# A change to a kernel

A Trainium2 kernel in Tile. Each change is traced through the code before it is run; then its result is given, and at the end why.

## The inputs

From the reference program:

~~~python
kernel_name = 'mk_conv_preact_d2_conv_nchw32_f4a4f8'
def setup_inputs(seed: int = 0):
    np.random.seed(seed)
    _w = jnp.asarray
    def _rec_inputs():
        import jax
        import jax.numpy as jnp
        _gk = jax.random.key(seed)
        x = 0.007807 + 0.1251 * jax.random.normal(jax.random.fold_in(_gk, 1), (32, 32, 128, 128), jnp.float32)
        return x
    x = _rec_inputs()
    def _L0_conv_setup():
        import jax, jax.numpy as jnp
        import numpy as np
        NUM_ITER = 5
        B_S, C, N_C = (32, 32, 128)
        key = jax.random.key(seed)
        X = jax.random.normal(key, (B_S, C, N_C, N_C), dtype=jnp.float32)
        A = jnp.einsum('bcij,bckj->bcik', X, X) / N_C
        A = A + 0.001 * jnp.eye(N_C, dtype=jnp.float32)
        return {'A': A}
    _L0_conv_all = _L0_conv_setup()
    _L0_conv_in = {k: v for k, v in _L0_conv_all.items() if k in ()}
    del _L0_conv_all
    def _L1_conv_setup():
        import jax, jax.numpy as jnp
        import numpy as np
        M1 = 32
        M2 = 32
        key = jax.random.key(seed)
        k1, k2, k3 = jax.random.split(key, 3)
        in_ch, out_ch = (32, 32)
        scale = 1.0 / (in_ch * out_ch)
        x = jax.random.normal(k1, (8, in_ch, 256, 256), dtype=jnp.float32)
        weights1 = scale * jax.random.uniform(k2, (in_ch, out_ch, M1, M2), dtype=jnp.float32)
        weights2 = scale * jax.random.uniform(k3, (in_ch, out_ch, M1, M2), dtype=jnp.float32)
        return {'x': x, 'weights1': weights1, 'weights2': weights2}
    _L1_conv_all = _L1_conv_setup()
    _L1_conv_in = {k: v for k, v in _L1_conv_all.items() if k in ('weights1', 'weights2', )}
    del _L1_conv_all
    return {
        "x": x,
        "L1_conv_weights1": _L1_conv_in["weights1"],
        "L1_conv_weights2": _L1_conv_in["weights2"],
    }
~~~

## The kernel

This version passes the check below.

~~~python
from contextlib import ExitStack
import concourse.bass as bass
import concourse.tile as tile
from concourse import mybir
from concourse.masks import make_identity
from concourse._compat import with_exitstack
F32 = mybir.dt.float32
AF = mybir.ActivationFunctionType
ALU = mybir.AluOpType
AX = mybir.AxisListType
PSUM = bass.MemoryType.PSUM
DRAM = bass.MemoryType.DRAM
P = 128
B = 32
C = 32
G = 16
LANES, LESS = 9, 5
FAR, NEAR = 27 / 9, 25 / 5
GROUPS = (20, 7, 3, 2)
QA = 3 + 12 ** (1 / 3)
QR = 2 * QA - 9
QD = 39 / QA
MS = 1 / QR
EYE = QD * MS * MS
QF = EYE / (36 / 16)
EYE_V = 3 * MS
EYE_Q = 36 / 39 * MS
QS = 16 / 39 * MS
TURNED = QS / MS
FIRST = GROUPS[0] - 1
MORE = FIRST * 8 + 6
NB = 8
EPS = 1e-5
K = 64
KK = 16
L = 32
T_FW = slice(0, 64)
T_FH = slice(64, 192)
T_IH = slice(192, 320)
T_IW = slice(320, 576)
T_COLS = 576
class InOrder:
    def __init__(self, tc):
        self.tensor, self.vector, self.scalar, self.gpsimd, self.sync = (
            Engine(tc, getattr(tc.nc, n)) for n in ("tensor", "vector", "scalar", "gpsimd", "sync")
        )
class Engine:
    def __init__(self, tc, engine):
        self.tc, self.engine = tc, engine
    def __getattr__(self, name):
        issue = getattr(self.engine, name)
        def issued(*args, **kw):
            return self.tc.keep_in_program_order(issue(*args, **kw))
        return issued
@with_exitstack
def conv_preact_kernel(
    ctx: ExitStack,
    tc: tile.TileContext,
    x: bass.AP,
    xt_in: bass.AP,
    xs_in: bass.AP,
    wk: bass.AP,
    table: bass.AP,
    out: bass.AP,
):
    nc = InOrder(tc)
    const = ctx.enter_context(tc.tile_pool(name="const", bufs=1))
    dram = ctx.enter_context(tc.tile_pool(name="dram", bufs=1, space=DRAM))
    tab = const.tile([P, T_COLS], F32, name="tab")
    nc.sync.dma_start(out=tab, in_=table)
    ident = const.tile([P, P], F32, name="ident")
    make_identity(tc.nc, ident)
    eye1 = const.tile([P, 1, P], F32, name="eye")
    nc.vector.tensor_scalar_mul(eye1[:, 0, :], ident, EYE)
    eye = eye1.to_broadcast([P, 4, P])
    eyes = []
    for n, f in (("v", EYE_V), ("q", EYE_Q), ("p", EYE_V * TURNED)):
        e = const.tile([P, 1, P], F32, name=f"eye_{n}")
        nc.vector.tensor_scalar_mul(e[:, 0, :], ident, f)
        eyes.append(e.to_broadcast([P, 4, P]))
    eye_v, eye_q, eye_p = eyes
    avg_mean = const.tile([P, P], F32, name="avg_mean")
    nc.vector.memset(avg_mean, -1.0 / 512)
    avg_v = const.tile([P, 1], F32, name="avg_v")
    nc.vector.memset(avg_v, 0.5 / (P * P))
    avg_0 = const.tile([P, 1], F32, name="avg_0")
    nc.vector.memset(avg_0, -P * P / 256)
    mid = [dram.tile([P, C, P], F32, name=f"mid{b}", tag=f"mid{b}") for b in range(B)]
    xs, od = [], []
    for i, n in enumerate(GROUPS):
        few = n <= NB
        shape = [KK // 2, P, n, 64] if few else [KK, P, B, 32]
        if i == len(GROUPS) - 1:
            od.append(dram.tile([4, KK, 16 * n, 64], F32, name=f"od{i}", tag=f"od{i}"))
            continue
        xs.append(dram.tile(shape, F32, name=f"xs{i}", tag=f"xs{i}"))
        shape = [KK, 4, 32, 8 * C] if few else [KK, 4, B, L * C]
        od.append(dram.tile(shape, F32, name=f"od{i}", tag=f"od{i}"))
    where = [(i, b) for i, n in enumerate(GROUPS) for b in range(n)]
    stp = ctx.enter_context(tc.tile_pool(name="stp", bufs=4))
    up = ctx.enter_context(tc.tile_pool(name="up", bufs=1))
    sp = ctx.enter_context(tc.tile_pool(name="sp", bufs=1))
    small = ctx.enter_context(tc.tile_pool(name="small", bufs=1))
    sets = ctx.enter_context(tc.tile_pool(name="sets", bufs=1))
    ps8 = ctx.enter_context(tc.tile_pool(name="ps8", bufs=8, space=PSUM))
    first = ExitStack()
    early = first.enter_context(tc.tile_pool(name="early", bufs=1, side="right"))
    modes = inv = None
    diags, plain = [], []
    def change():
        nonlocal modes, inv, early
        first.close()
        early = None
        modes = ctx.enter_context(tc.tile_pool(name="modes", bufs=1, side="right"))
        inv = ctx.enter_context(tc.tile_pool(name="inv", bufs=1, side="right"))
        for i in range(2):
            diags.append(modes.tile([P, 2048], F32, name=f"diag{i}"))
            plain.append(modes.tile([P, 1024], F32, name=f"plain{i}"))
    tail = False
    def page(name):
        return modes.tile([P, 1024], F32, tag="page", name=name, bufs=3)
    def bank():
        return ps8.tile([P, 4, P], F32, tag="ps", name="ps")
    def warm(n):
        ps = bank()
        for _ in range(n):
            nc.tensor.matmul(ps, ident, tab[:, 0:512], start=True, stop=True)
    def root(v, n, s):
        s0 = small.tile([P, n], F32, tag="root_0", name="root_0")
        nc.scalar.activation(s0, v, AF.Sqrt)
        yield
        q = small.tile([P, n], F32, tag="root_1", name="root_1")
        nc.vector.reciprocal(q, s0)
        nc.vector.tensor_mul(q, q, v)
        nc.vector.tensor_tensor(q, q, s0, ALU.add)
        nc.vector.tensor_scalar_mul(s, q, 0.5)
    def moments(st, ms, tag):
        n = st.shape[1]
        f = st.rearrange("p g (e t) -> p g e t", t=3)
        nc.vector.tensor_reduce(ms, f[:, :, :, 1], AX.X, ALU.add)
        yield from pause
        pm = bank()[:, 0, 0:n]
        nc.tensor.matmul(pm, avg_mean, ms, start=True, stop=True)
        nm = small.tile([P, n], F32, tag=f"{tag}_nm", name=f"{tag}_nm", bufs=2)
        nc.vector.tensor_scalar_mul(nm, pm, 2.0)
        d = small.tile([P, n, 2], F32, tag=f"{tag}_d", name=f"{tag}_d")
        nc.vector.tensor_tensor(
            d, f[:, :, :, 1], nm[:, :, None].to_broadcast([P, n, 2]), ALU.add
        )
        nc.vector.tensor_mul(d, d, d)
        nc.vector.scalar_tensor_tensor(d, d, 128.0, f[:, :, :, 2], ALU.mult, ALU.add)
        return nm, d
    pause = (None, None)
    def kept(issued):
        return issued
    def prep(bs, made):
        n = len(bs)
        nc_, ng = n * C, n * G
        first_b = bs[0]
        st = small.tile([P, ng, 6], F32, tag="a_st", name=f"a_st{first_b}", bufs=2)
        tiles = []
        parts = [(b, i) for b in bs for i in range(C // 4)]
        ahead = 3 if first_b else 8
        def load(k):
            b, i = parts[k]
            if first_b or i < 4:
                t = stp.tile([P, 2, 2 * P], F32, tag="xs", name=f"xs{b}_{i}")
            else:
                t = four("turn", True).rearrange("p (j c) x -> p j (c x)", j=2)
            src = xs_in[b, :, 2 * i : 2 * i + 2].rearrange("p g h c -> p g (h c)")
            kept(nc.scalar.dma_start(out=t, in_=src))
            tiles.append(t)
        for k in range(ahead):
            load(k)
        yield
        for k in range(len(parts)):
            for j in range(2):
                nc.vector.bn_stats(st[:, 2 * k + j, :], tiles[k][:, j, :])
            yield
            if k + ahead < len(parts):
                load(k + ahead)
        ms = small.tile([P, ng], F32, tag="a_ms", name=f"a_ms{first_b}")
        nm, d = yield from moments(st, ms, "a")
        yield from pause
        pq = bank()[:, 0, 0:nc_]
        nc.tensor.matmul(pq, avg_mean, d.rearrange("p g c -> p (g c)"), start=True, stop=True)
        if not first_b:
            warm(5)
        v = small.tile([P, nc_ + ng], F32, tag="a_v", name=f"a_v{first_b}")
        nc.vector.tensor_scalar_mul(v[:, 0:nc_], pq, -512 / (P * P))
        yield
        vg = small.tile([P, ng], F32, tag="a_vg", name=f"a_vg{first_b}")
        nc.vector.tensor_reduce(
            vg, v[:, 0:nc_].rearrange("p (g c) -> p g c", c=2), AX.X, ALU.add
        )
        nc.vector.tensor_scalar(v[:, nc_:], vg, 0.5, EPS, ALU.mult, ALU.add)
        yield
        s = small.tile([P, nc_ + ng], F32, tag="a_r_s", name=f"a_r_s{first_b}", bufs=2)
        yield from root(v, nc_ + ng, s)
        iv = small.tile([P, nc_ + ng], F32, tag="a_inv", name=f"a_inv{first_b}")
        nc.vector.reciprocal(iv, s)
        yield
        sc = small.tile([P, nc_], F32, tag="a_sc", name=f"a_sc{first_b}", bufs=2)
        nc.vector.tensor_scalar_mul(sc, iv[:, 0:nc_], MS / P)
        off = small.tile([P, ng, 2], F32, tag="a_off", name=f"a_off{first_b}", bufs=2)
        nc.vector.tensor_tensor(
            off,
            sc.rearrange("p (g c) -> p g c", c=2),
            nm[:, :, None].to_broadcast([P, ng, 2]),
            ALU.mult,
        )
        off = off.rearrange("p g c -> p (g c)")
        sn = small.tile([P, nc_], F32, tag="a_t_s", name=f"a_t_s{first_b}", bufs=3)
        for k, b in enumerate(bs):
            g, c = slice(k * G, k * G + G), slice(k * C, k * C + C)
            made[b] = (nm[:, g], sc[:, c], off[:, c], sn[:, c])
        yield
        nn = small.tile([P, ng, 2], F32, tag="a_d", name=f"a_n{first_b}")
        nc.vector.tensor_tensor(
            nn,
            s[:, 0:nc_].rearrange("p (g c) -> p g c", c=2),
            iv[:, nc_:, None].to_broadcast([P, ng, 2]),
            ALU.mult,
        )
        nn = nn.rearrange("p g c -> p (g c)")
        for far in sorted({is_far(b) for b in bs}):
            of = [k for k, b in enumerate(bs) if is_far(b) == far]
            c = slice(of[0] * C, of[-1] * C + C)
            f = EYE_Q * QS if far else EYE * QF
            nc.vector.tensor_scalar_mul(nn[:, c], nn[:, c], P * (1.5 / f) ** 2)
        yield
        yield from root(nn, nc_, sn)
        yield
    rooms = dict(b=(4, 6), xt=(10, 5), x=(3, 2), r=(4, 0), v=(3, 2), w=(3, 2), q=(4, 2))
    rooms.update(my=(4, 3), mb=(2, 4), t=(3, 2), y4=(2, 2), turn=(0, 4))
    turns = dict.fromkeys(rooms, 0)
    def four(tag, more):
        n, m = rooms[tag]
        shape = [P, 4, 2, P] if tag == "my" else [P, 4, P]
        if more:
            turns[tag] += 1
            if turns[tag] % (n + m) >= n:
                return early.tile(shape, F32, tag=tag + "_early", name=tag, bufs=m)
        return sets.tile(shape, F32, tag=tag, name=tag, bufs=n)
    def taken(ps, tag, more, f=1.0):
        t = four(tag, more)
        if f == 1.0:
            nc.scalar.copy(t, ps)
        else:
            nc.scalar.mul(t, ps, f)
        return t
    def plus(ps, f, t, tag, more):
        s = four(tag, more)
        nc.vector.scalar_tensor_tensor(s, ps, f, t, ALU.mult, ALU.add)
        return s
    def blocks(t):
        return t.rearrange("p c x -> p (c x)").rearrange("p (a c j) -> p a c j", a=4, c=4)
    def minus(eye, m, t):
        nc.gpsimd.tensor_tensor(t, eye, m, ALU.subtract)
        return t
    def products(lhsT, rhs):
        ps = bank()
        for j in range(4):
            nc.tensor.matmul(ps[:, j, :], lhsT[:, j], rhs[:, j], start=True, stop=True)
        return ps
    def transposed(t):
        ps = bank()
        for j in range(4):
            nc.tensor.transpose(ps[:, j, :], t[:, j, :], ident)
        return ps
    def is_far(b):
        return 0 < b < FIRST
    def has_more(b, g):
        return b * (C // 4) + g < MORE
    raw = {}
    def fetch(b, g):
        queue = nc.sync if is_far(b) else nc.scalar
        xt, t = four("xt", has_more(b, g)), four("b", has_more(b, g))
        kept(queue.dma_start(out=t, in_=x[b, :, 4 * g : 4 * g + 4, :]))
        kept(queue.dma_start(out=xt, in_=xt_in[b, :, 4 * g : 4 * g + 4, :]))
        raw[b, g] = xt, t
    norms = []
    def staged(b, g, nm, sc, off, sn):
        m = four("x", has_more(b, g))
        xt, mb = raw.pop((b, g))
        def on_scalar(t, x, offset, scale, c):
            c = slice(c, c + 1)
            kept(
                nc.scalar.activation(t, x, AF.Identity, bias=offset[:, c], scale=scale[:, c])
            )
        for j in range(4):
            c = 4 * g + j
            if j < 2 or not is_far(b):
                kept(
                    nc.gpsimd.tensor_scalar(
                        m[:, j, :],
                        xt[:, j, :],
                        nm[:, c // 2 : c // 2 + 1],
                        sc[:, c : c + 1],
                        ALU.add,
                        ALU.mult,
                    )
                )
            else:
                on_scalar(m[:, j, :], xt[:, j, :], off, sc, c)
            on_scalar(mb[:, j, :], mb[:, j, :], off, sc, c)
            yield
        v = minus(eye_v, mb, four("v", True)) if is_far(b) else None
        ready.append((xt, m, mb, v))
        yield
    def near_quartic(m, mb, more):
        v = plus(m, -QA * MS, products(mb, m), "v", more)
        yield
        r = four("r", more)
        nc.gpsimd.tensor_tensor(r, mb, eye, ALU.add)
        yield
        w = plus(transposed(v), 1.0, r, "w", more)
        yield from rest
        q = plus(products(v, w), QF / (16 * MS**4), eye, "q", more)
        yield from rest
        return q
    def turned(ps, more):
        t = four("turn", more)
        nc.vector.transpose(blocks(t), ps.rearrange("p c (i b) -> p b c i", b=4))
        return t
    def away(t):
        held = dram.tile([P, 512], F32, name="turn", tag="turn", bufs=12)
        kept(nc.sync.dma_start(out=held, in_=t.rearrange("p c x -> p (c x)")))
        return held
    def back(held, tag, more):
        t = four(tag, more)
        src = held.rearrange("(a i) (b x) -> (i b) a x", a=4, b=4)
        into = t.rearrange("p c x -> p (c x)").rearrange("p (a x) -> p a x", a=4)
        kept(nc.sync.dma_start(out=into, in_=src))
        return t
    def by_rows(t):
        return blocks(t).rearrange("p a c j -> p c a j")
    def far_quartic(m, mb, v, f, later, more):
        ps = products(m, mb)
        held = away(turned(ps, more))
        if later:
            yield
        nc.vector.scalar_tensor_tensor(v, ps, 1 / (9 * MS), v, ALU.mult, ALU.add)
        if not later:
            yield
        minus(eye_q, m, m)
        yield
        w = back(held, "w", more)
        yield
        yield from rest
        q = plus(products(v, by_rows(w)), 9 / (39 * MS**2 * f**2), m, "q", more)
        yield from rest
        return q
    rest = (None, None)
    def newton(g, sn, xt, m, mb, v, far, more):
        qf, et, eye_t = (QS, EYE_Q, eye_q) if far else (QF, EYE, eye)
        if far:
            q = yield from far_quartic(m, mb, v, 1.0, False, more)
        else:
            q = yield from near_quartic(m, mb, more)
        my = four("my", more)
        y = my[:, :, 0, :]
        nc.scalar.mul(y, products(q, mb if far else m), 1 / (MS * qf))
        yield from rest
        m = my[:, :, 1, :]
        ps = products(y, q) if far else products(q, y)
        if far:
            held = away(turned(ps, more))
            yield
            nc.scalar.mul(m, ps, MS / qf)
            yield
            mb = back(held, "mb", more)
            yield from rest
            yield from rest
            v = four("r", more)
            form = "p c (a j) -> p c a j"
            minus(eye_p.rearrange(form, a=4), by_rows(mb), v.rearrange(form, a=4))
            q = yield from far_quartic(m, by_rows(mb), v, TURNED, True, more)
            w, y4 = four("t", more), four("y4", more)
            nc.scalar.mul(w, products(q, by_rows(mb)), 1 / (MS * qf * TURNED))
            ps = products(q, y)
            for j in range(4):
                c = 4 * g + j
                nc.scalar.mul(y4[:, j, :], ps[:, j, :], sn[:, c : c + 1])
        else:
            nc.scalar.mul(m, ps, MS / qf)
            yield from rest
            mb = taken(transposed(m), "mb", more)
            yield from rest
            q = yield from near_quartic(m, mb, more)
            both = [bank().rearrange("p (j k) x -> p j k x", k=2) for _ in range(2)]
            for j in range(4):
                nc.tensor.matmul(both[j // 2][:, j % 2], q[:, j], my[:, j], start=True, stop=True)
            w, y4 = four("t", more), four("y4", more)
            for h in range(2):
                nc.scalar.mul(w[:, 2 * h : 2 * h + 2, :], both[h][:, :, 1, :], 1 / (MS * qf))
            for j in range(4):
                c = 4 * g + j
                nc.scalar.mul(y4[:, j, :], both[j // 2][:, j % 2, 0, :], sn[:, c : c + 1])
        yield from rest
        t = plus(products(w, q), -0.5 * et / (1.5 * qf), eye_t, "t", more)
        yield from rest
        ps = products(y4, t) if far else products(t, y4)
        nc.vector.tensor_tensor(xt, ps, xt, ALU.add)
        if not todo and lanes.count(None) == LANES - 1:
            warm(2)
        yield
    folds = {}
    settled = []
    def settle(b, g, st, xt):
        kept(nc.sync.dma_start(out=mid[b][:, 4 * g : 4 * g + 4, :], in_=xt))
        if g % 2 == 0:
            folds[b, g // 2] = sets.tile([P, 8, P], F32, tag="fold", name=f"fold{b}_{g}", bufs=3)
        f = folds[b, g // 2][:, 4 * (g % 2) : 4 * (g % 2) + 4, :]
        for half, op in enumerate((ALU.add, ALU.subtract)):
            nc.gpsimd.tensor_tensor(
                f[:, :, 64 * half : 64 * half + 64], xt[:, :, 0:64], xt[:, :, 64:128], op
            )
        for j in range(2):
            at = 8 * (g // 2 % 2) + 4 * (g // 4) + 2 * (g % 2) + j
            nc.vector.bn_stats(
                st[:, at, :], xt[:, 2 * j : 2 * j + 2, :].rearrange("p c h -> p (c h)")
            )
        settled.append(rounds)
        yield
    def forward(b, q, u):
        yield
        fs = [folds.pop((b, 2 * q + i)) for i in range(2)]
        ps = bank()
        out = ps.rearrange("p j x -> p (j x)").rearrange("p (c h) -> p c h", h=64)
        cos, sin = (slice(T_FW.start + 32 * i, T_FW.start + 32 * i + 32) for i in range(2))
        for i in (1, 0):
            rows = slice(64 * i + 32, 64 * i + 64)
            kept(
                nc.tensor.matmul(
                    out[rows, :, 1:64], tab[:, sin], fs[i][:, :, 65:128], start=True, stop=True
                )
            )
            rows = slice(64 * i, 64 * i + 32)
            kept(
                nc.tensor.matmul(out[rows], tab[:, cos], fs[i][:, :, 0:64], start=True, stop=True)
            )
        for i in (1, 0):
            rows = slice(64 * i + 32, 64 * i + 64)
            kept(
                nc.tensor.matmul(
                    out[rows, :, 0], tab[:, cos], fs[i][:, :, 64], start=True, stop=True
                )
            )
        nc.vector.transpose(
            u[:, q].rearrange("p c a l -> p (c a l)"), ps.rearrange("p j x -> p (j x)")
        )
        yield
    scales = {}
    def summed(b, st):
        mq = small.tile([P, 2, G], F32, tag="b_mq", name=f"b_mq{b}")
        _, d = yield from moments(st, mq[:, 0, :], "b")
        yield
        nc.vector.tensor_reduce(mq[:, 1, :], d, AX.X, ALU.add)
        wide = small.tile([P, 2, G, 2], F32, tag="b_wide", name=f"b_wide{b}")
        nc.vector.tensor_copy(wide, mq[:, :, :, None].to_broadcast([P, 2, G, 2]))
        wide = wide.rearrange("p k g c -> p k (g c)")
        yield from pause
        pv = bank()[:, 0, :]
        for i in range(4):
            rows = slice(C * i, C * i + C)
            nc.tensor.matmul(pv[rows, 0:1], wide[:, 1, :], avg_v, start=True, stop=True)
        nc.tensor.matmul(pv[0:C, 1:2], wide[:, 0, :], avg_0, start=True, stop=True)
        v = small.tile([P, 2], F32, tag="b_v", name=f"b_v{b}")
        nc.vector.tensor_scalar(v[:, 0:1], pv[:, 0:1], 1.0, EPS, ALU.mult, ALU.add)
        nc.vector.tensor_copy(v[0:C, 1:2], pv[0:C, 1:2])
        yield
        s = small.tile([P, 3], F32, tag="b_r", name=f"b_r{b}")
        nc.scalar.activation(s[:, 0:1], v[:, 0:1], AF.Sqrt)
        yield
        nc.vector.reciprocal(s[:, 1:2], s[:, 0:1])
        nc.vector.tensor_scalar(
            s[:, 2:3], v[:, 0:1], s[:, 1:2], s[:, 1:2], ALU.mult, ALU.mult
        )
        nc.vector.tensor_scalar(s[:, 2:3], s[:, 2:3], -0.5, 1.5, ALU.mult, ALU.add)
        r = small.tile([P, 1], F32, tag="b_inv", name=f"b_inv{b}")
        nc.vector.tensor_mul(r, s[:, 1:2], s[:, 2:3])
        scales[b] = v, r
        yield
    def spectrum(b, u):
        uv = u.rearrange("p q c a (t e l) -> p a e t (q c) l", e=2, l=4)
        ps = [bank() for _ in range(2)]
        for a in range(2):
            for i in range(2):
                for e in range(2):
                    rows = slice(64 * i, 64 * i + 64)
                    nc.tensor.matmul(
                        ps[i][64 * e : 64 * e + 64, 0:2, :],
                        tab[rows, T_FH.start + a * K : T_FH.start + (a + 1) * K],
                        uv[rows, a, e],
                        start=(a == 0),
                        stop=(a == 1),
                    )
        z = sp.tile([P, 4, P], F32, tag="sp", name="z", bufs=2)
        for i in range(2):
            nc.scalar.copy(
                z.rearrange("p t (l i c) -> p t l i c", i=2, c=G)[:, :, :, i, :],
                ps[i].rearrange("p a x -> p (a x)")[:, 0:256].rearrange(
                    "p (t c l) -> p t l c", c=G, l=4
                ),
            )
        yield
        v, r = scales.pop(b)
        ps = transposed(z)
        spec = sp.tile([P, 4, P], F32, tag="sp", name=f"spec{b}", bufs=2)
        spec = spec.rearrange("p a x -> p (a x)").rearrange("p (k q t) -> p k q t", q=4, t=8)
        nc.scalar.activation(
            spec.rearrange("p k q t -> p t (k q)"),
            ps.rearrange("p t (e k) -> p (t e) k", e=2),
            AF.Identity,
            scale=r,
        )
        yield
        nc.vector.scalar_tensor_tensor(
            spec[0:C, 0, 0, 0:1], v[0:C, 1:2], r[0:C], spec[0:C, 0, 0, 0:1], ALU.mult, ALU.add
        )
        yield
        i, j = where[b]
        if i == len(xs):
            for e, t in enumerate(diags):
                for l4 in range(4):
                    rows = slice(32 * l4, 32 * l4 + 32)
                    copy = nc.scalar.copy if l4 % 2 else nc.vector.tensor_copy
                    copy(
                        t.rearrange("p (m b l f) -> p m b l f", b=2, l=4, f=4)[rows, :, j, l4, :],
                        spec[rows, 8 * e : 8 * e + 8].rearrange("p k q (h f) -> p (k q h) f", f=4),
                    )
            if tail:
                warm(2)
            yield
            return
        kept(
            nc.sync.dma_start(
                out=xs[i][:, :, j, :].rearrange("k p m -> p k m"),
                in_=spec.rearrange("p (k e) q t -> p k (e q t)", e=KK // xs[i].shape[0]),
            )
        )
        yield
    def wide_products(i):
        n = GROUPS[i]
        wts = [t.rearrange("p (l q t o) -> p l q t o", l=4, q=4, t=4) for t in diags]
        xks = [t.rearrange("p (b m) -> p b m", b=B) for t in plain]
        def load(step):
            kk, h = divmod(step, 2)
            for l4 in range(4):
                rows = slice(32 * l4, 32 * l4 + 32)
                kept(nc.sync.dma_start(out=wts[h][rows, l4], in_=wk[kk, rows, h]))
            if not h:
                kept(nc.sync.dma_start(out=xks[kk % 2][:, 0:n, :], in_=xs[i][kk, :, 0:n, :]))
        def store(kk, om):
            kept(
                nc.sync.dma_start(
                    out=od[i][kk].rearrange("q b x -> (q b) x"),
                    in_=om,
                )
            )
        for t in diags + plain:
            nc.gpsimd.memset(t, 0.0)
        load(0)
        load(1)
        done = None
        for step in range(2 * KK):
            yield
            kk, h = divmod(step, 2)
            wt, xk = wts[h], xks[kk % 2]
            if not h:
                om = page(f"om{i}_{kk}")
            pm = bank()
            for t in range(4):
                for q in range(4):
                    nc.tensor.matmul(
                        pm[32 * q : 32 * q + 32, t, :],
                        xk[:, :, 8 * q + 4 * h + t],
                        wt[:, :, q, t, :],
                        start=True,
                        stop=True,
                    )
            nc.scalar.copy(
                om.rearrange("p (o l) -> p o l", l=L)[:, :, 16 * h : 16 * h + 16],
                pm.rearrange("p t (l o) -> p o (t l)", l=4),
            )
            if done and not h:
                store(*done)
            if h:
                done = kk, om
            if step + 2 < 2 * KK:
                load(step + 2)
        store(*done)
        yield
    def small_products(i):
        n = GROUPS[i]
        parts = [slice(32 * q, 32 * q + 4 * n) for q in range(4)] if n < NB else [slice(0, P)]
        size = 4 * n * 64
        xks = [
            t[:, size * j : size * j + size].rearrange("p (b m) -> p b m", m=64)
            for t in diags
            for j in range(2048 // size)
        ]
        wts = [t.rearrange("p (e q t o) -> p e q t o", e=2, q=4, t=4) for t in plain]
        def load_weights(kk):
            kept(nc.sync.dma_start(out=wts[kk % len(wts)], in_=wk[kk]))
        def load_spectra(k2):
            for l4 in range(4):
                rows = slice(32 * l4, 32 * l4 + 32)
                kept(
                    nc.sync.dma_start(
                        out=xks[k2 % len(xks)][rows, n * l4 : n * l4 + n, :],
                        in_=xs[i][k2, rows, 0:n, :],
                    )
                )
        def store(k2, om):
            for rows in parts:
                kept(
                    nc.sync.dma_start(
                        out=od[i][2 * k2 : 2 * k2 + 2].rearrange("e q b x -> (q b) e x")[rows],
                        in_=om.rearrange("p (e x) -> p e x", e=2)[rows],
                    )
                )
        for t in diags:
            nc.gpsimd.memset(t, 0.0)
        for kk in range(2):
            load_weights(kk)
        for k2 in range(len(xks)):
            load_spectra(k2)
        done = None
        for kk in range(KK):
            yield
            if kk % 2:
                yield
            k2, e = divmod(kk, 2)
            wt, xk = wts[kk % len(wts)], xks[k2 % len(xks)]
            if not e:
                pm = bank()
            for t in range(8):
                for q in range(4):
                    nc.tensor.matmul(
                        pm[32 * q : 32 * q + 4 * n, 2 * e + t // 4, 32 * (t % 4) : 32 * (t % 4) + 32],
                        xk[:, :, 32 * e + 8 * q + t],
                        wt[:, t // 4, q, t % 4, :],
                        start=True,
                        stop=True,
                    )
            if kk + len(wts) < KK:
                load_weights(kk + len(wts))
            if done and not e:
                store(*done)
            if e:
                om = page(f"om{i}_{k2}")[:, 0:512]
                for j, rows in enumerate(parts):
                    copy = nc.vector.tensor_copy if j % 2 else nc.scalar.copy
                    copy(om[rows], pm.rearrange("p a x -> p (a x)")[rows])
                done = k2, om
                if k2 + len(xks) < KK // 2:
                    load_spectra(k2 + len(xks))
        store(*done)
        if i == len(GROUPS) - 2:
            for t in diags:
                nc.gpsimd.memset(t, 0.0)
            for kk in range(2):
                load_weights(kk)
        yield
    def last_products(i):
        for e in range(2):
            load_input(B - GROUPS[i], e)
        for kk in range(KK):
            if kk % 4 == 0:
                yield
                om = page(f"om{i}_{kk}").rearrange("p (f s o) -> p s f o", f=4, s=8)
            if kk % 2 == 0:
                pm = bank()
            for h in range(2):
                if kk < 2:
                    wt = plain[kk][:, 512 * h : 512 * h + 512].rearrange("p (q x) -> p q x", q=4)
                else:
                    wt = late_wts[2 * kk - 4 + h]
                for q in range(4):
                    m = 8 * (kk % 8) + 2 * q + h
                    nc.tensor.matmul(
                        pm[32 * q : 32 * q + 32, 2 * (kk % 2) + h, :],
                        diags[kk // 8][:, 32 * m : 32 * m + 32],
                        wt[:, q, :],
                        start=True,
                        stop=True,
                    )
            if kk % 2:
                half = kk % 4 // 2
                copy = nc.vector.tensor_copy if half else nc.scalar.copy
                copy(
                    om[:, 4 * half : 4 * half + 4], pm.rearrange("p s (f o) -> p s f o", f=4)
                )
            if kk % 4 == 3:
                for f in range(4):
                    queue = nc.scalar if f % 2 else nc.sync
                    kept(
                        queue.dma_start(
                            out=od[i][f, kk - 3 : kk + 1].rearrange("k r x -> r k x"),
                            in_=om[f::4, :, f, :].rearrange("p (k h) o -> p k (h o)", h=2),
                        )
                    )
        warm(9)
        yield
    def weights():
        kinds = [("b", 2)] * 3 + [("x", 2), ("b", 4), ("x", 4), ("x", 10)]
        kinds += [("my", 11)] * 2 + [("r", 12)] * 3 + [("mb", 15)] * 2 + [("v", 15)] * 2
        kinds += [("w", 16)] * 2 + [("my", 16), ("r", 17), ("v", 18)] + [("q", 19)] * 3
        first = B * C // 4 - 10
        spare = []
        for half in range(4, 2 * KK):
            while not spare:
                if kinds and kinds[0][1] <= len(steps_of_last):
                    t = four(kinds.pop(0)[0], False)
                elif len(settled) > first and settled[first] < rounds - 4:
                    t = four("xt", False)
                    first += 1
                else:
                    yield
                    continue
                spare.extend([t] if len(t.shape) == 3 else [t[:, :, k, :] for k in range(2)])
            t = spare.pop(0)
            late_wts.append(t)
            kept(
                nc.sync.dma_start(
                    out=t, in_=wk[half // 2, :, half % 2].rearrange("p q t o -> p q (t o)")
                )
            )
            yield
    obs = {}
    yts = {}
    def load_products(b):
        if b < B and b not in obs:
            g, n = where[b]
            few = GROUPS[g] <= NB
            ob = page(f"or{b}") if few else inv.tile([P, 1024], F32, tag="ob", name=f"ob{b}", bufs=2)
            if g == len(GROUPS) - 1:
                pass
            elif few:
                src, dst = od[g][:, :, n : 4 * GROUPS[g] : GROUPS[g], :].rearrange("k q l x -> (k q) l x"), "p (l x) -> p l x"
            else:
                src, dst = od[g][:, :, n, :].rearrange("k q x -> (k q) x"), "p (l x) -> p (l x)"
            if g == len(GROUPS) - 1:
                src = od[g].rearrange("f k (q b l) x -> b f k q (l x)", q=4, l=4)[n]
                src, dst = src.rearrange("f k q x -> (k q) f x"), "p (l x) -> p l x"
            for e in range(2):
                kept(nc.sync.dma_start(out=ob[64 * e : 64 * e + 64].rearrange(dst, l=4), in_=src))
            obs[b] = ob
    def load_input(b, e):
        if b >= B or (b, e) in yts:
            return
        yts[b, e] = []
        for i in range(2):
            o = 16 * e + 8 * i
            turn = len(yts) + i
            if len(settled) == B * C // 4 and not folds and turn % 3 == 2:
                y = sets.tile([P, 8, P], F32, tag="fold", name=f"yt{b}_{o}", bufs=3)
            else:
                y = inv.tile([P, 8, P], F32, tag="yt", name=f"yt{b}_{o}", bufs=6)
            kept(nc.sync.dma_start(out=y, in_=mid[b][:, o : o + 8, :]))
            yts[b, e].append(y)
    stores = []
    def store():
        while stores:
            b, o, y = stores.pop(0)
            kept((nc.scalar if tail else nc.sync).dma_start(out=out[b, :, o : o + 8, :], in_=y))
    sums = []
    holding = []
    def unfold():
        while sums:
            b, o, y, d = sums.pop(0)
            engine = nc.vector if tail and o % 16 else nc.gpsimd
            for half, op in enumerate((ALU.subtract, ALU.add)):
                yh = y[:, :, 64 * half : 64 * half + 64]
                engine.tensor_tensor(yh, yh, d, op)
            stores.append((b, o, y))
    placed = {}
    def place(b):
        if GROUPS[where[b][0]] > NB:
            placed[b] = obs[b]
            return
        ob = placed[b] = inv.tile([P, 1024], F32, tag="ob", name=f"ob{b}", bufs=2)
        if where[b][0] == len(GROUPS) - 1:
            for h, copy in enumerate((nc.scalar.copy, nc.vector.tensor_copy)):
                copy(
                    ob.rearrange("p (o h f l) -> p h o f l", h=2, f=4, l=4)[:, h],
                    obs[b].rearrange("p (f l h o) -> p h o f l", f=4, l=4, h=2)[:, h],
                )
        else:
            nc.scalar.copy(
                ob.rearrange("p (o t l) -> p o t l", t=8, l=4),
                obs[b].rearrange("p (l t o) -> p o t l", l=4, t=8),
            )
    def inverse(b):
        more = where[b][1] < GROUPS[where[b][0]] - 1
        if b not in placed:
            load_products(b)
            if tail and more:
                load_products(b + 1)
            load_input(b, 0)
            yield
            place(b)
            if not tail:
                yield
        ob = placed.pop(b).rearrange("p (e j m) -> p e j m", e=2, j=4)
        if more:
            load_products(b + 1)
        pg = [bank() for _ in range(2)]
        for j in range(4):
            for e in range(2):
                rows = slice(64 * e, 64 * e + 64)
                nc.tensor.matmul(
                    pg[e][:, j, :], ob[rows, e, j, :], tab[rows, T_IH], start=True, stop=True
                )
        gts = []
        for e in range(2):
            gts.append(inv.tile([P, 4, P], F32, tag="gt", name=f"gt{b}_{e}", bufs=3))
            nc.scalar.copy(gts[e], pg[e])
        if tail and more:
            place(b + 1)
        store()
        load_input(b, 1)
        unfold()
        yield
        for e in range(2):
            store()
            py = [bank().rearrange("p j x -> p (j x)") for _ in range(4)]
            py = [p.rearrange("p (c x) -> p c x", c=4) for p in py]
            cos, sin = (slice(T_IW.start + P * i, T_IW.start + P * i + P) for i in range(2))
            for table, h in ((cos, slice(0, 65)), (sin, slice(65, 128))):
                for i in range(4):
                    rows = slice(32 * i, 32 * i + 32)
                    nc.tensor.matmul(
                        py[i][:, :, h],
                        tab[rows, table],
                        gts[e][rows, :, h],
                        start=True,
                        stop=True,
                    )
            d = page(f"d{b}_{e}").rearrange("p (c h) -> p c h", h=64)
            for i in range(2):
                for j in range(2):
                    n = 2 * (1 - i) + j
                    nc.scalar.copy(d[:, 4 * n : 4 * n + 4, :], py[n][:, :, 64:128])
                for j in range(2):
                    y = yts[b, e][i][:, 4 * j : 4 * j + 4, :]
                    y = y.rearrange("p c (s h) -> p c s h", s=2)
                    half = py[2 * i + j][:, :, None, 0:64].to_broadcast([P, 4, 2, 64])
                    nc.vector.tensor_tensor(y, half, y, ALU.add)
                unfold()
                sums.append((b, 16 * e + 8 * i, yts[b, e][i], d[:, 8 * i : 8 * i + 8, :]))
                if not i:
                    holding.append(b)
                    yield
                    holding.pop()
                    store()
            if e and more:
                load_input(b + 1, 0)
                if b + 1 not in placed:
                    place(b + 1)
            yield
        if not more:
            unfold()
            yield
            store()
    made = {}
    preps = []
    posts = []
    specs = []
    prods = []
    backs = []
    def step(queue):
        while queue and next(queue[0], queue) is queue:
            queue.pop(0)
    late_wts = []
    steps_of_last = []
    loads = []
    rounds = 0
    lanes = [None] * LANES
    due = 0
    todo = [(b, g) for b in range(B) for g in range(C // 4)]
    fetches = list(todo)
    stages = list(todo)
    ready = []
    ended = {}
    def stage():
        b, g = stages.pop(0)
        if g == 0:
            while b not in made:
                step(preps)
        while coming and (b, g) >= coming[0][0]:
            preps.append(prep(coming.pop(0)[1], made))
        norms.append(staged(b, g, *made[b]))
        if fetches:
            fetch(*fetches.pop(0))
    def end(b, g, xt):
        if g == 0:
            u = up.tile([P, 2, 8, 2, L], F32, tag="u", name=f"u{b}")
            st = small.tile([P, G, 6], F32, tag="b_st", name=f"b_st{b}", bufs=2)
            ended[b] = (u, st)
        u, st = ended[b]
        posts.append(settle(b, g, st, xt))
        if g == C // 4 - 1:
            posts.append(then(summed(b, st)))
        if g % 4 == 3:
            posts.append(forward(b, g // 4, u))
        if g == C // 4 - 1:
            posts.append(last(b, u))
    def then(following):
        specs.append(following)
        return
        yield
    def last(b, u):
        specs.append(spectrum(b, u))
        i, n = where[b]
        if n == GROUPS[i] - 1:
            specs.append(follow(i))
        return
        yield
    def follow(i):
        if i == len(GROUPS) - 1:
            prods.append(last_products(i))
        else:
            prods.append((small_products if GROUPS[i] <= NB else wide_products)(i))
        backs.append(finish(prods))
        for b in range(B):
            if where[b][0] == i:
                backs.append(inverse(b))
        yield
    def finish(queue):
        while queue:
            yield
    preps.append(prep([0], made))
    step(preps)
    coming = [((0, 0), [1])] + [((b - 2, 4 if b < FIRST else 2), [b, b + 1]) for b in range(2, B, 2)]
    fetch(*fetches.pop(0))
    stage()
    fetch(*fetches.pop(0))
    while todo or any(lanes) or posts or specs or prods or backs:
        tail = not todo and not any(lanes)
        if early and len(settled) >= MORE:
            change()
        for i in range(LANES):
            step(norms)
            step(loads)
            far = todo and is_far(todo[0][0])
            under_way = [is_far(lane[0]) for lane in lanes if lane]
            room = far or under_way.count(False) + 0.6 * under_way.count(True) < LESS
            if lanes[i] is None and todo and room and rounds >= due:
                due = max(due, rounds - 1) + (FAR if far else NEAR)
                while norms:
                    step(norms)
                b, g = todo.pop(0)
                xt = ready[0][0]
                lanes[i] = (b, g, xt, newton(g, made[b][3], *ready.pop(0), far, has_more(b, g)))
                if stages:
                    stage()
                if not todo:
                    loads.append(weights())
            if lanes[i] is not None:
                b, g, xt, steps = lanes[i]
                if (b, g) == (B - 1, C // 4 - 1):
                    steps_of_last.append(rounds)
                if next(steps, lanes) is lanes:
                    lanes[i] = None
                    end(b, g, xt)
            if i == 1 and (early or rounds % 2):
                step(preps)
            if i == 2 or tail:
                step(specs)
            if i == 3 or tail:
                step(posts)
            turn = rounds % 10 in (0, 3, 7)
            if i == 0 and not turn or tail:
                step(prods)
            if i == 0 and (turn or holding) or tail and not (posts or specs):
                step(backs)
        rounds += 1
def _order():
    import numpy as np
    return np.concatenate([np.arange(65), np.arange(127, 64, -1)])
def _table():
    import numpy as np
    k = np.concatenate([np.arange(32), np.arange(96, 128)]).reshape(4, KK).T.reshape(K)
    n = _order()
    row = 2 * np.pi * (np.outer(n, k) % P) / P
    col = 2 * np.pi * (np.outer(n, np.arange(L)) % P) / P
    t = np.zeros((P, T_COLS))
    t[:, T_FW] = np.concatenate([np.cos(col), np.sin(col)], 1)
    half = np.concatenate([np.cos(row), -np.sin(row)], 1)[0:64]
    half[0] = np.concatenate([k % 2 == 0, k % 2 == 1])
    half = half.reshape(2, 32, 2, K).transpose(2, 1, 0, 3).reshape(64, P)
    t[:, T_FH] = np.tile(half, (2, 1))
    half = np.concatenate([np.cos(row)[0:64], np.sin(row)[0:64]])
    half[0], half[64] = k % 2 == 0, -(k % 2)
    t[:, T_IH] = np.tile(half.T, (2, 1))
    t[:, T_IW] = np.tile(np.concatenate([np.cos(col).T, np.sin(col).T], 1) / (P * P), (4, 1))
    return t.astype(np.float32)
_OUT = (B, P, C, P)
def kernel(**inputs):
    import numpy as np
    import concourse.bacc as bacc
    from concourse.bass_utils import run_bass_kernel_spmd
    nc = bacc.Bacc("TRN2", target_bir_lowering=False, num_devices=1)
    order = _order()
    x = np.asarray(inputs["x"])[:, :, order][..., order]
    w = np.stack([np.asarray(inputs[f"L1_conv_weights{i}"]) for i in (1, 2)])
    w = w.reshape(2, 2, 2, 8, 2, 4, 4, 2, KK, 2, 4, 4)
    w = w.transpose(8, 11, 2, 1, 3, 9, 0, 7, 10, 4, 6, 5)
    arrays = {
        "in_x": np.ascontiguousarray(x.transpose(0, 2, 1, 3)),
        "in_xs": np.ascontiguousarray(
            x.transpose(0, 3, 1, 2).reshape(B, P, G, 2, P).transpose(0, 1, 2, 4, 3)
        ),
        "in_xt": np.ascontiguousarray(x.transpose(0, 3, 1, 2)),
        "in_wk": np.ascontiguousarray(w).reshape(KK, P, 2, 4, 4, C),
        "in_table": _table(),
    }
    aps = {
        n: nc.dram_tensor(n, a.shape, mybir.dt.from_np(a.dtype), kind="ExternalInput").ap()
        for n, a in arrays.items()
    }
    args = [aps[f"in_{n}"] for n in ("x", "xt", "xs", "wk", "table")]
    args.append(nc.dram_tensor("out", _OUT, F32, kind="ExternalOutput").ap())
    with tile.TileContext(nc) as tc:
        conv_preact_kernel(tc, *args)
    r = run_bass_kernel_spmd(nc, [arrays], core_ids=[0])
    out = np.empty((B, C, P, P), np.float32)
    out[:, :, order[:, None], order[None, :]] = r.results[0]["out"].transpose(0, 2, 3, 1)
    return out
~~~

## The check

Each version is built for the chip and then run in the instruction-level simulator with its race detector on. The run must end, and the outputs must be finite and agree with the reference within bounds. A version can fail by a data race, a semaphore race, a deadlock, NaN or inf, wrong values, a read of memory that it has not written, or a refusal by the build. The simulator fills memory that was never written with NaN and refuses most reads of bytes that still belong to an earlier tile. Tile gives a tile its slot at its first write; tiles of one tag take their slots in the order in which the code first writes them, while other ready work may be reordered; a deadlock over slots is found when the kernel is built. The race detector takes semaphore waits and drains, with what follows from them, as order. Queue order serves between TensorE's matmuls and transposes, except in the row-tile case below; on another engine it does not order a compute instruction's write after an earlier compute instruction's read, whatever the distance. It also counts as data races, when nothing orders them, two engines on one PSUM bank and 32-partition quadrant, reads included; two matmuls from different row tiles of one tiling mode into one bank and quadrant; and two Pool instructions in which different Q7 cores both read or both write the same 16 partitions, the cores being counted from each operand's start partition. A wait on an engine's compute instruction covers its earlier compute instructions. Most reads of SBUF or PSUM bytes last written under another tensor's name are refused, padding included.

## Change 1, to the kernel above

~~~diff
--- before.py
+++ after.py
@@ -97,7 +97,7 @@
         shape = [KK, 4, 32, 8 * C] if few else [KK, 4, B, L * C]
         od.append(dram.tile(shape, F32, name=f"od{i}", tag=f"od{i}"))
     where = [(i, b) for i, n in enumerate(GROUPS) for b in range(n)]
-    stp = ctx.enter_context(tc.tile_pool(name="stp", bufs=4))
+    stp = ctx.enter_context(tc.tile_pool(name="stp", bufs=6))
     up = ctx.enter_context(tc.tile_pool(name="up", bufs=1))
     sp = ctx.enter_context(tc.tile_pool(name="sp", bufs=1))
     small = ctx.enter_context(tc.tile_pool(name="small", bufs=1))
@@ -160,7 +160,7 @@
         st = small.tile([P, ng, 6], F32, tag="a_st", name=f"a_st{first_b}", bufs=2)
         tiles = []
         parts = [(b, i) for b in bs for i in range(C // 4)]
-        ahead = 3 if first_b else 8
+        ahead = 5 if first_b else 8
         def load(k):
             b, i = parts[k]
             if first_b or i < 4:
@@ -231,7 +231,7 @@
         yield
         yield from root(nn, nc_, sn)
         yield
-    rooms = dict(b=(4, 6), xt=(10, 5), x=(3, 2), r=(4, 0), v=(3, 2), w=(3, 2), q=(4, 2))
+    rooms = dict(b=(4, 6), xt=(10, 4), x=(3, 2), r=(3, 0), v=(3, 2), w=(3, 2), q=(3, 3))
     rooms.update(my=(4, 3), mb=(2, 4), t=(3, 2), y4=(2, 2), turn=(0, 4))
     turns = dict.fromkeys(rooms, 0)
     def four(tag, more):
@@ -274,7 +274,7 @@
         return b * (C // 4) + g < MORE
     raw = {}
     def fetch(b, g):
-        queue = nc.sync if is_far(b) else nc.scalar
+        queue = nc.sync if b else nc.scalar
         xt, t = four("xt", has_more(b, g)), four("b", has_more(b, g))
         kept(queue.dma_start(out=t, in_=x[b, :, 4 * g : 4 * g + 4, :]))
         kept(queue.dma_start(out=xt, in_=xt_in[b, :, 4 * g : 4 * g + 4, :]))
@@ -309,10 +309,10 @@
         ready.append((xt, m, mb, v))
         yield
     def near_quartic(m, mb, more):
-        v = plus(m, -QA * MS, products(mb, m), "v", more)
-        yield
         r = four("r", more)
         nc.gpsimd.tensor_tensor(r, mb, eye, ALU.add)
+        v = plus(m, -QA * MS, products(mb, m), "v", more)
+        yield
         yield
         w = plus(transposed(v), 1.0, r, "w", more)
         yield from rest
@@ -707,7 +707,7 @@
     def weights():
         kinds = [("b", 2)] * 3 + [("x", 2), ("b", 4), ("x", 4), ("x", 10)]
         kinds += [("my", 11)] * 2 + [("r", 12)] * 3 + [("mb", 15)] * 2 + [("v", 15)] * 2
-        kinds += [("w", 16)] * 2 + [("my", 16), ("r", 17), ("v", 18)] + [("q", 19)] * 3
+        kinds += [("w", 16)] * 2 + [("my", 16), ("y4", 19), ("v", 18)] + [("q", 19)] * 2 + [("q", 21)]
         first = B * C // 4 - 10
         spare = []
         for half in range(4, 2 * KK):
~~~

### Trace

1. Diff, in order.
 - `stp` goes from 4 to 6 bufs. Its tile is [P, 2, 256] F32, 2048 B per partition.
 - `ahead` goes from 3 to 5 for later preps.
 - `rooms`: `xt` early 5→4, `r` 4→3 in `sets`, `q` (4,2)→(3,3).
 - `fetch` uses the sync queue for every b except 0.
 - `near_quartic` allocates and writes `r` before `v`, followed by two bare yields.
 - `weights()` has `("r", 17)` replaced by `("y4", 19)`, and the third `q` moved to threshold 21.

2. Space. `stp` adds 4096 B. `sets` loses 2048 B for `r` and 2048 B for `q`. `early` loses 2048 B for `xt` and gains 2048 B for `q`. Both sides net to zero, so the build has the same room as before.

3. `stp` depth. A later prep loads 5 tiles and reloads one per read tile: at most 5 or 6 are named ahead, against 6 slots. Each is released by `bn_stats(... tiles[k][:, j, :])`. The first prep keeps 8 ahead as 4 `xs` plus 4 `turn`, with `turn=(0, 4)`. It holds.

4. Queue change. `fetch` writes fresh tiles from input DRAM that nothing writes. Tile places the waits on tile reuse whichever queue issues the DMA. Harmless.

5. `near_quartic`. Pool reads `mb` and `eye` and writes `r`; Vector reads `r` only in `w = plus(transposed(v), 1.0, r, "w", more)`. Both operands of the Pool add are SBUF, which is legal since the Trainium skill (PSUM page) bars Pool from PSUM only. Yields before `w` remain two.

6. Question: does the late use of sets slots as weight buffers still leave one for the last lane? Call numbers of `newton` for (31, 7), a near block, where each `rest` yields twice:
 - 1: `r`, `v`. 3: `w`. 5: `q`. 7: `my`. 9: `m`. 11: `mb`.
 - 13: second `near_quartic`, `r` and `v`. 15: `w`. 17: `q`. 19: `t`, `y4`. 21: `t`. 23: final add.
 Before the change the second `r` came at call 14.

7. `steps_of_last.append(rounds)` runs before each `next`, so its length is n once call n starts. `step(loads)` runs once per i, nine times between two calls of the lane. Each step takes one buffer half, and `kinds` goes first when its threshold is met:
 - length 2: b, b, b, x. Length 4: b, x. Length 10: x.
 - length 11: two `my`, four steps of nine.
 - length 12: `[("r", 12)] * 3`, three steps of nine, before call 13.

8. Could the 28 halves (`range(4, 2 * KK)`) run out before `r`? The kinds before it give 3+1+1+1+1+4 = 11. `xt` can give at most ten, from `first` = 246 to 255. That is 21, and three `r` make 24, within 28. All three `r` are therefore taken at length 12.

9. `four("r", False)` returns `sets.tile(... tag="r", bufs=3)`, since `more` is false. `has_more` is likewise false for block (31, 7): index 255 against MORE = 158. So all three slots of `r` are first written by weight DMAs. The lane's second `r`, at call 13, comes next in program order and needs one of them back.

10. Who frees a weight slot? Only the read in `last_products`: `wt = late_wts[2 * kk - 4 + h]`, a matmul. That generator enters `prods` through `follow(i)`, after `spectrum` of b = 31, which needs `fold` data of group (31, 7), the result of the blocked lane. Its matmuls read `diags`, filled from that spectrum, and are behind the lane's `products(v, w)` on TensorE. Cycle: `r` of call 13 → weight matmul → spectrum of 31 → lane's final add → `w` → `r`. With four slots one stayed free here, and `("r", 17)` took it only after call 15's read. No reordering helps, as first writes of one tag keep code order.

11. Remaining places. `y4` at 19: two slots, the lane's written at call 19 before the length-19 steps reach it; the other is free. `q` at 19: the lane holds one of three, two are taken; the third at 21 follows the read by `products(w, q)` in call 21. `w` at 16: the second waits for call 17's products, which does not depend on it. `xt` with 4 early slots: 14 in total during `early`, while fewer than nine lanes plus a few fetched blocks hold them. No further fault was traced.

12. Weighing. Space, races and values close; the slot cycle over `r` is independent of schedule. The forecast is that the build finds a deadlock over slots of tag `r`.

Verdict before the run: it deadlocks (chance of passing: 4 in 100).

### Result

The version deadlocked.

~~~text
DeadlockException: Deadlock detected!
Tile r_36830 (needed by I-36831, InstTensorTensor from kernel.py::53) is waiting for a slot of tag 'r' (without tag= or offset=, a tile's tag is its name) of pool 'sets' (bufs=3); all of that tag's slots are held by r_36824, r_36826, r_36828.
Tile mb_36894 (needed by I-36895, InstDMACopy from kernel.py::53) is waiting for a slot of tag 'mb' (without tag= or offset=, a tile's tag is its name) of pool 'sets' (bufs=2); all of that tag's slots are held by mb_36802, mb_36892.
If the tiles on a line above must be live at the same time, raise bufs= for their tag or give some of them another tag.
  line 1027, in kernel: with tile.TileContext(nc) as tc:
~~~

## Trying a fix

Steps 9 and 10 found this fault: `r_36824`, `r_36826` and `r_36828` are the three length-12 weight tiles, and `r_36830` is the tile of call 13. `mb_36894` likely waits for the lane's `mb_36802`, which that blocked add reads. Taking two `r` leaves one slot.

~~~diff
--- before.py
+++ after.py
@@ -707,5 +707,5 @@
     def weights():
         kinds = [("b", 2)] * 3 + [("x", 2), ("b", 4), ("x", 4), ("x", 10)]
-        kinds += [("my", 11)] * 2 + [("r", 12)] * 3 + [("mb", 15)] * 2 + [("v", 15)] * 2
+        kinds += [("my", 11)] * 2 + [("r", 12)] * 2 + [("mb", 15)] * 2 + [("v", 15)] * 2
         kinds += [("w", 16)] * 2 + [("my", 16), ("y4", 19), ("v", 18)] + [("q", 19)] * 2 + [("q", 21)]
         first = B * C // 4 - 10
~~~

Two weight tiles leave the third slot of `r` for call 13, and its add then frees `mb`. The kinds now supply 26 halves and `xt` up to ten, against 28 needed, so one half moves to a later kind. Space is unchanged. The risk is a later wait over `y4` or `q`, or a race that the deadlock hid; the thresholds 19 and 21 follow the lane's own writes and reads, so a pass is expected. Chance of passing: 87 in 100.

The patched version passed the check.

The pass confirms that two `r` at 12 leave the slot that call 13 needs; the patched version was not run on a chip. The patch cures the cycle and gives up one early weight half. "one half moves to a later kind" is not certain: `xt` may supply it. A third `r` at 17, after call 15's read, would be another place. No run tested the change's other hunks alone.

## Why change 1 failed

The deciding rule is the checker's: a tile gets its slot at its first write, and first writes of one tag keep code order. A weight half holds its slot until `last_products` reads it, and that read needs the last block's result. Before the change `r=(4, 0)` left a slot beside the three weight halves, and `("r", 17)` borrowed it only after `w` at call 15 had read the lane's `r`.

On a chip. The build stops while the instructions are being ordered, so no program exists and nothing reaches a chip.

The trace in hindsight. Steps 7 to 10 decided it, and they hold. Two statements in step 11 are false. "the second waits for call 17's products": `w` has three `sets` slots and the lane's call-15 tile holds one, so two weight halves fit without that read. "fewer than nine lanes": `LANES` is 9, and far blocks skip the `LESS` limit; one starts every 3 rounds and makes its final add at call 27, its lane being freed at the next call, so nine can run. Neither touches the finding. The patched version keeps the `y4` and `q` entries and the `xt` depth, so its pass settles those doubts for the build and simulator.

To carry over. When a tag's `bufs` is cut, count every tile that borrows the tag for a long hold, here weights kept until the last products, and check that a slot is left at the last step of the pipeline that still has to write it.
